# A change to a kernel

A Trainium2 kernel in raw Bass. Each change is traced through the code before it is run; then its result is given, and at the end why.

## The inputs

From the reference program:

~~~python
kernel_name = 'mk_adaln_d1_jaxref_r4_9f3fa3'
~~~

The reference program's inputs, by name, type and shape:

~~~text
L0_attn_x: float32 [1, 4096, 256]
L0_attn_mem: float32 [64, 256]
L0_attn_wq: float32 [256, 256]
L0_attn_wk: float32 [256, 256]
L0_attn_wv: float32 [256, 256]
L0_attn_wo: float32 [256, 256]
L0_attn_w1: float32 [1024, 256]
L0_attn_b1: float32 [1024]
L0_attn_w2: float32 [256, 1024]
L0_attn_b2: float32 [256]
L0_attn_lin1: float32 [256, 256]
L0_attn_lin2: float32 [256, 256]
L0_attn_alpha: float32 []
L0_attn_theta: float32 []
L0_ffn_wg: float32 [64, 256]
L0_ffn_shared_w1: float32 [1536, 256]
L0_ffn_shared_w2: float32 [256, 768]
L0_ffn_expert_w1: float32 [64, 1536, 256]
L0_ffn_expert_w2: float32 [64, 256, 768]
L0_c: float32 [1, 256]
L0_wmod: float32 [256, 1536]
~~~

## The kernel

This version passes the check below. Parts that the changes do not touch are left out, as marked.

~~~python
import math
from contextlib import ExitStack
import concourse.bass as bass
from concourse import mybir
F32 = mybir.dt.float32
F32R = mybir.dt.float32r
BF16 = mybir.dt.bfloat16
I32 = mybir.dt.int32
U32 = mybir.dt.uint32
ALU = mybir.AluOpType
ACT = mybir.ActivationFunctionType
AX = mybir.AxisListType.X
P = 128
D = 256
DC = D // P
HID = 1024
HC = HID // P
HEADS = 4
DH = D // HEADS
MEM = 64
TOKENS = 4096
TILES = TOKENS // P
CH = 512
TPC = CH // P
CHUNKS = TOKENS // CH
E = 64
# ... lines 27 to 32 left out
QUAD = 4
# ... lines 34 to 37 left out
NEG = -1e30
# ... lines 39 to 43 left out
def wait_past(engine, sem, value):
    if isinstance(value, int) and value <= 0:
        return
    engine.wait_ge(sem, value)
def wait_apart(engine, sem, value, passed):
    engine.wait_ge(sem, value)
    engine.sem_inc(passed, 1)
def flat(a):
    names = "abcd"[:len(a.shape) - 1]
    return a.rearrange(f"p {' '.join(names)} -> p ({' '.join(names)})")
# ... lines 54 to 70 left out
def inverse_sqrt(dve, done, calls, y, var, t, part=range(RSQRT_OPS)):
# ... lines 72 to 85 left out
UNIT = 32
ROW_BYTES = -(-ROW * 4 // UNIT) * UNIT
def to_line(nc, where, name, used):
    over = used % LINE
    if over:
        where.enter_context(nc.sbuf_tensor(name, [P, (LINE - over) // 4], F32))
def shared_buffers(nc, ctx, inner):
    def sb(where, name, shape, dt=F32):
        return where.enter_context(nc.sbuf_tensor(name, shape, dt))
    return {
        "mod": sb(ctx, "mod", [P, 6, D]),
# ... lines 97 to 100 left out
        "w1T": [sb(inner, f"w1T_{part}", [P, DC, HID], F32R) for part in ("high", "low")],
        "small": sb(inner, "small", [P, SHIFT // 4]),
        "w2T": [sb(inner, f"w2T_{part}", [P, HC, D], F32R) for part in ("high", "low")],
        "b1c": sb(inner, "b1c", [P, HC]),
        "b2c": sb(inner, "b2c", [P, DC]),
        "pair": [sb(inner, f"pair_{part}", [P, HC, P], F32R) for part in ("high", "low")],
# ... lines 107 to 111 left out
def memory_stage(nc, T, buf, psum, S):
    with ExitStack() as ctx:
        def sb(name, shape, dt=F32):
            return ctx.enter_context(nc.sbuf_tensor("a_" + name, shape, dt))
        def split(name, shape):
            return sb(name + "_high", shape, F32R), sb(name + "_low", shape, F32R)
        w1T, w2T, mod, ident, b1c, b2c = (buf[k] for k in ("w1T", "w2T", "mod", "ident", "b1c", "b2c"))
        alpha = sb("alpha", [P, 1])
        theta = sb("theta", [P, 1])
        keep = sb("keep", [P, 1])
        step = sb("step", [P, 1])
# ... lines 123 to 125 left out
        slot_id = sb("slot_id", [P, 2], I32)
# ... lines 127 to 136 stand in the diff
        with ExitStack() as at_first:
            wqk_raw = at_first.enter_context(nc.sbuf_tensor("a_wqk", [P, 2, DC, D], F32))[:]
        wqk = wqk_high, sb("wqk_low", [P, 2, DC, D], F32R)
        to_line(nc, ctx, "a_line", SHIFT)
        woT = sb("woT", [P, DC, D])
# ... lines 142 to 155 stand in the diff
        xms = [split(f"xms{q}", [P, D]) for q in range(4)]
# ... lines 157 to 161 left out
        logit = sb("logit", [P, HEADS, P])
# ... lines 163 to 165 left out
        swa = sb("swa", [P, D])
# ... lines 167 to 169 left out
        gp = sb("gp", [P, HID])
# ... lines 171 to 176 left out
        with ExitStack() as at_first:
            raw = [at_first.enter_context(nc.sbuf_tensor(f"a_raw{i}", [P, HID], F32))[:] for i in range(8)]
        dzs = [split(f"dz{p}", [P, HID]) for p in range(2)]
# ... lines 180 to 186 stand in the diff
        def bank(b, n=CH):
            return psum[b][:, 0:n]
# ... lines 189 to 192 left out
        def halves(w):
            a = w[:].rearrange("p a b -> p (a b)")
            return a[:, 0:HID], a[:, HID:2 * HID]
        def mm(out, lhsT, rhs, first, last):
            return nc.tensor.matmul(out, lhsT, rhs, start=first, stop=last, skip_group_check=True)
        LAST = TILES
# ... lines 199 to 206 left out
        def ahead(n):
            return not isinstance(n, int) or n + 2 <= LAST
        slots = T["slots"].rearrange("(e r) d -> r e d", e=E)
        CLEARED = E // (TILES // 2)
        def known(n, least):
            return not isinstance(n, int) or n >= least
        x_rows = T["x"]
        x_chunks = T["x"].rearrange("(c t p) d -> c p t d", p=P, t=TPC)
        block = ctx.enter_context(nc.Block())
        @block.sync
# ... lines 217 to 241 stand in the diff
            sp.wait_ge(S("stats"), 1)
# ... lines 243 to 252 stand in the diff
                    sp.wait_ge(S("xT"), n + 1)
                    sp.dma_start(T["xT"][bass.ds((n - 1) * P, P), :], flat(xT[:])).then_inc(S("xT_out"), 16)
# ... lines 255 to 258 left out
            def clear_slots(i):
                part = bass.ds(i * CLEARED, CLEARED)
                for half, rows in enumerate((P, CAP_B)):
# ... lines 262 to 268 stand in the diff
            load_chunk(4)
# ... lines 270 to 278 stand in the diff
                    .then_inc(S("spare_out"), 16)
# ... lines 280 to 298 left out
        def _(pool):
# ... lines 300 to 307 left out
            pool.tensor_copy(xm[0][:], x_in[0][:]).then_inc(S("xm"), 1)
# ... lines 309 to 326 left out
            pool.iota(slot_id[:, 1:2], pattern=[[0, 1]], base=TOKENS + P, channel_multiplier=1).then_inc(S("slot_id"), 1)
# ... lines 328 to 338 stand in the diff
                    pool.wait_ge(S("dz_low"), 2 * LAST + 2)
# ... lines 340 to 348 stand in the diff
                        wait_apart(pool, S("s_mm"), n, S("passed_pool"))
                    for part in kT:
                        ins = pool.tensor_copy(part[:, :, 0, :], part[:, :, 2, :].bitcast(F32))
                    ins.then_inc(S("k_kept"), 1)
                pool.wait_ge(S("xm_high"), n + 1)
                wait_past(pool, S("dW_mm"), 4 * n - 8)
                pool.tensor_tensor(xms[q][1][:], xm[q % 2][:], xms[q][0][:].bitcast(F32), ALU.subtract)\
                    .then_inc(S("xm_low"), 1)
                if known(n, 2):
# ... lines 358 to 371 stand in the diff
                pool.wait_ge(S("om"), n + 1)
                pool.wait_ge(S("h"), n + 1)
                pool.tensor_tensor(om[:], h[:], om[:], ALU.mult).then_inc(S("h_om"), 1)
# ... lines 375 to 382 stand in the diff
                if known(n, 1) and not known(n, 2):
                    pool.wait_ge(S("stats"), 4)
# ... lines 385 to 389 left out
        def _(act):
            act.wait_ge(S("cond_in"), 16)
            act.activation(cond_s[:], cond[:], ACT.Sigmoid).then_inc(S("cond_s"), 1)
            def weight_high(name, raw, high):
                act.wait_ge(S(name), 16)
                act.copy(high, raw).then_inc(S("w_high"), 1)
            def turned(n, p):
                act.wait_ge(S("xT_mm"), n + 1)
                if not known(n, 2):
                    wait_past(act, S("k_mm"), n)
                wait_past(act, S("xT_out"), (n - 1) * 16)
                act.copy(flat(xT[:]), bank(6, D)).then_inc(S("xT"), 1)
                wait_past(act, S("z_mm"), 2 * n - 2)
                act.copy(xTs[0][:, :, 1 - p, :], bank(6, D).rearrange("p (c t) -> p c t", c=DC)).then_inc(S("xT_high"), 1)
# ... lines 404 to 428 left out
            def dz_high(m, pm):
                if m is LAST:
                    act.wait_ge(S("dW1_even"), 1)
                else:
                    wait_past(act, S("dW_mm"), 4 * m - 4 * pm)
                if not known(m, 1):
                    act.wait_ge(S("mod_mm"), 3)
                    act.wait_ge(S("stats"), 5)
                elif not known(m, 2):
                    act.wait_ge(S("stats"), CHUNKS)
                for g in range(2):
# ... lines 440 to 450 stand in the diff
                       .then_inc(S("q_high"), 1)
                    act.copy(kT[0][:, :, 2, :], psum[0][:, D:2 * D].rearrange("p (c t) -> p c t", c=DC))\
                       .then_inc(S("k_high"), 1)
                elif p:
                    act.wait_ge(S("q_mm"), pairs + 1)
                    act.wait_ge(S("s_mm"), n)
                    act.activation(flat(qT[0][:]), bank(0), ACT.Copy, scale=Q_SCALE).then_inc(S("q_high"), 1)
                    act.wait_ge(S("k_mm"), pairs + 2)
                    act.wait_ge(S("k_kept"), pairs + 1)
# ... lines 460 to 469 stand in the diff
                    act.copy(v[:, p, :], bank(1, D)).then_inc(S("v"), 1)
                    error_high(n - 1, 1 - p)
                act.wait_ge(S("xm"), n + 1)
                wait_past(act, S("dW_mm"), 4 * n - 8)
# ... lines 474 to 476 left out
                if not known(n, 1):
                    act.wait_ge(S("ones"), 1)
                act.activation(table[:], ones[:, 0:1], ACT.Exp)
                act.wait_ge(S("npeak"), n + 1)
                for s in range(HEADS):
# ... lines 482 to 495 stand in the diff
                    normalise(n + 2, p, pairs + 1 + p)
# ... lines 497 to 499 left out
                for g in range(2):
                    act.wait_ge(S("hT_mm"), 2 * n + g + 1)
                    wait_past(act, S("pred_mm"), n)
# ... lines 503 to 535 stand in the diff
            error_high(LAST, 0)
            act.wait_ge(S("xT_first"), 16)
            act.wait_ge(S("pred_mm"), LAST + 1)
            act.copy(flat(hT[0][:]), first_xT(buf)).then_inc(S("xT_first_high"), 1)
            dz_high(LAST, 0)
            for j in range(4):
                act.wait_ge(S("dW"), 4 * (LAST - 1) + j + 1)
                k, part = j // 2, slice((j % 2) * CH, (j % 2 + 1) * CH)
# ... lines 544 to 549 left out
        def _(dve):
            def weight_low(i, raw, pair):
                dve.wait_ge(S("w_high"), i)
                dve.tensor_tensor(pair[1], raw, pair[0].bitcast(F32), ALU.subtract).then_inc(S("w_low"), 1)
            def statistics(c):
                dve.wait_ge(S(f"x_pre{c}"), 16)
                wait_past(dve, S("moments"), c)
                for t in range(TPC):
                    ins = dve.bn_stats(stats[:, t, :], x_pre[c][:, t, :])
                ins.then_inc(S("stats"), 1)
                dve.wait_ge(S("stats"), c + 1)
                for t in range(TPC):
                    ins = dve.bn_aggr(moments[:, c * TPC + t, :], stats[:, t, :])
                ins.then_inc(S("moments"), 1)
            dve.wait_ge(S("cond_s"), 1)
            dve.tensor_tensor(cond_s[:], cond_s[:], cond[:], ALU.mult).then_inc(S("cond_silu"), 1)
            dve.wait_ge(S("cond_silu"), 1)
            dve.wait_ge(S("ones"), 1)
# ... lines 568 to 576 stand in the diff
                inverse_sqrt(dve, S("rstd"), call, rstd[:, cols], moments[:, cols, 1], half[:, cols], part)
                if part[-1] == RSQRT_OPS - 1:
                    dve.scalar_tensor_tensor(out=offset[:, cols], in0=moments[:, cols, 0], scalar=-1.0, in1=rstd[:, cols],
                                             op0=ALU.mult, op1=ALU.mult).then_inc(S("offset"), 1)
            def modulate(n, p):
                dve.wait_ge(S("xn"), n)
                xn = psum[6][:, D:2 * D]
                dve.tensor_tensor(xn, xn, mod[:, 1, :], ALU.mult).then_inc(S("xm_scaled"), 1)
                wait_past(dve, S("xT_mm"), n - 1)
                wait_past(dve, S("xm_low"), n - 1)
                dve.wait_ge(S("xm_scaled"), n)
                dve.tensor_tensor(xm[p][:], xn, mod[:, 0, :], ALU.add).then_inc(S("xm"), 1)
            def turned_low(n, p):
                dve.wait_ge(S("xT_high"), n + 1)
                wait_past(dve, S("z_mm"), 2 * n - 2)
                dve.tensor_tensor(xTs[1][:, :, 1 - p, :], bank(6, D).rearrange("p (c t) -> p c t", c=DC),
                                  xTs[0][:, :, 1 - p, :].bitcast(F32), ALU.subtract)\
                   .then_inc(S("xT_low"), 1)
            def error_low(m, pm):
# ... lines 596 to 601 stand in the diff
                dve.tensor_tensor(flat(eT[1][:]), bank(2, D), flat(eT[0][:]).bitcast(F32), ALU.subtract)\
                   .then_inc(S("eT_low"), 1)
            def grad_z(m):
                dve.wait_ge(S("gp"), m + 1)
                wait_past(dve, S("dz_high"), 2 * m)
                wait_past(dve, S("dz_low"), 2 * m)
                wait_past(dve, S("dz_sum"), m)
                for g in range(2):
                    dve.wait_ge(S("dh_mm"), 2 * m + g + 1)
                    dve.tensor_tensor(dz[:, g * CH:(g + 1) * CH], bank((7, 0)[g]), gp[:, g * CH:(g + 1) * CH],
                                      ALU.mult).then_inc(S("dz"), 1)
            def grad_z_low(m, pm):
                for g in range(2):
                    dve.wait_ge(S("dz_high"), 2 * m + g + 1)
                    c = slice(g * CH, (g + 1) * CH)
                    dve.tensor_tensor(dzs[pm][1][:, c], dz[:, c], dzs[pm][0][:, c].bitcast(F32), ALU.subtract)\
                       .then_inc(S("dz_low"), 1)
            def gather_dW(b, into, banks, js=range(4)):
                for j in js:
                    part = into[:, j // 2, (j % 2) * CH:(j % 2 + 1) * CH]
                    dve.wait_ge(S("dW_mm"), 4 * b + j + 1)
# ... lines 623 to 630 stand in the diff
                turned = bank(1).rearrange("p (s i) -> p s i", s=HEADS)
                dve.tensor_tensor(probT[:, :, p, :], turned, own_T[:].unsqueeze(1).to_broadcast([P, HEADS, P]), ALU.mult)\
                   .then_inc(S("probT"), 1)
                dve.wait_ge(S("probT"), 2 * n + 1)
                dve.tensor_tensor(probT[:, :, 1 - p, :], turned, probT[:, :, p, :], ALU.subtract).then_inc(S("probT"), 1)
            def body(n, q, pairs):
# ... lines 637 to 645 left out
                elif p:
# ... lines 647 to 650 left out
                    dve.tensor_tensor(kT[1][:, :, 1:3, :], bank(3).rearrange("p (c t j) -> p c t j", c=DC, t=2),
                                      kT[0][:, :, 1:3, :].bitcast(F32), ALU.subtract).then_inc(S("qk"), 1)
                if first:
                    for k in range(DC):
# ... lines 655 to 663 stand in the diff
                for b in range(2):
                    if not first:
                        wait_apart(dve, S("previous"), 2 * n - 1 + b, S("passed_dve"))
                    dve.copy_predicated(logit[:, 2 * b:2 * b + 2, seen], chosen, scores_of(b, 1)[:, :, seen]).then_inc(S("picked"), 1)
# ... lines 668 to 672 left out
                for g in range(2):
                    dve.wait_ge(S("z_mm"), 2 * n + g + 1)
                    wait_past(dve, S("h"), n)
# ... lines 676 to 748 stand in the diff
                dve.scalar_tensor_tensor(out=e[:], in0=bank(7, D), scalar=step[:, 0:1], in1=b2row[:],
                                         op0=ALU.mult, op1=ALU.add).then_inc(S("pred"), 1)
# ... lines 751 to 757 left out
                dve.wait_ge(S("h_high"), n + 1)
# ... lines 759 to 770 stand in the diff
            grad_z(LAST)
            grad_z_low(LAST, 0)
            def w1_low(j):
                k, part = j // 2, slice((j % 2) * CH, (j % 2 + 1) * CH)
# ... lines 775 to 782 left out
            for b, at in ((b1c, slice(0, HC)), (b2c, slice(HC, HC + DC))):
# ... lines 784 to 790 stand in the diff
            def modulations(js):
                pe.wait_ge(S("cond_w"), 1)
                for j in js:
                    pe.wait_ge(S(f"wmod_in{j}"), 16)
                    for k in range(DC):
                        ins = mm(bank(MOD_BANK[j]), cond_w[:, k, :], wmod[j][:, k, :], k == 0, k == DC - 1)
                    ins.then_inc(S("mod_mm"), 1)
            def turn(out, src):
                return nc.tensor.transpose(out, src, ident[:])
            def turn_x(n, p):
                pe.wait_ge(S("xm"), n + 1)
                wait_past(pe, S("zb"), 2 * n - 2 if known(n, 2) else 2 * n)
                for k in range(DC):
                    ins = turn(psum[6][:, k * P:(k + 1) * P], xm[p][:, k * P:(k + 1) * P])
# ... lines 805 to 810 stand in the diff
                    turn(psum[2][:, k * P:(k + 1) * P], e[:, k * P:(k + 1) * P])
                for k in range(DC):
                    ins = turn(psum[2][:, D + k * P:D + (k + 1) * P], swa[:, k * P:(k + 1) * P])
                ins.then_inc(S("eT_mm"), 1)
# ... lines 815 to 821 stand in the diff
                                       cut(w2n, slice(None), k, slice(g * CH, (g + 1) * CH)), k == 0, k == DC - 1)
# ... lines 823 to 825 left out
                pe.wait_ge(S("h_low"), b + len(tiles))
# ... lines 827 to 845 left out
            def gradient(n, q):
                if q % 2 == 0:
                    part = gradient_w2(n - 2, (0, 1), (1, 2, 3, 4))
                else:
                    part = gradient_w1(n - 2, ((q + 1) % 4, (q + 2) % 4), (1, 2, 3, 4))
# ... lines 851 to 874 left out
            def queries_and_keys(n):
# ... lines 876 to 881 stand in the diff
                        for k in range(DC):
                            ins = mm_split(nc, psum[at][:, c * D:(c + 1) * D],
                                           cut(wqk, slice(None), part, k, slice(c * P, (c + 1) * P)),
                                           [flat(a[:, k, :, :]) for a in xTs], k == 0, k == DC - 1)
                    ins.then_inc(S(done), 1)
# ... lines 887 to 895 left out
            def body(n, q, pairs):
                first = not known(n, 1)
                p = q % 2
                if first:
                    pe.wait_ge(S("wqk_in"), 16)
                    pe.wait_ge(S("xT"), 1)
                    for j in range(4):
                        for k in range(DC):
# ... lines 904 to 915 stand in the diff
                pe.wait_ge(S("qk"), pairs_done(q, pairs))
# ... lines 917 to 923 left out
                if first:
# ... lines 925 to 936 stand in the diff
# ... lines 937 to 941 left out
                for g in range(2):
# ... lines 943 to 946 left out
                    ins.then_inc(S("hT_mm"), 1)
                if first:
                    turn_x(1, 1)
# ... lines 950 to 956 stand in the diff
# ... lines 957 to 963 left out
                if first:
                    pe.wait_ge(S("mod_copied"), 1)
                for k in range(HC):
# ... lines 967 to 984 stand in the diff
                for j in range(4):
                    ins = mm_split(nc, bank(3 + j),
                                   cut(xms[at], slice(None), slice((j // 2) * P, (j // 2 + 1) * P)),
# ... lines 988 to 1030 left out
def token_stage(nc, ctx, T, buf, psum, S):
    def sb(name, shape, dt=F32):
        return ctx.enter_context(nc.sbuf_tensor("b_" + name, shape, dt))
    def split(name, shape):
        return sb(name + "_high", shape, F32R), sb(name + "_low", shape, F32R)
    w1T, w2T, mod, ident, b1c, b2c = (buf[k] for k in ("w1T", "w2T", "mod", "ident", "b1c", "b2c"))
# ... lines 1037 to 1044 left out
    before = sb("before", [P, P], BF16)
# ... lines 1046 to 1051 left out
    hidden = buf["early"][:].rearrange("p (j n) -> p j n", j=HC)
    om = sb("om", [P, TPC, D])
# ... lines 1054 to 1069 left out
    stats = sb("stats", [P, TPC, 6])
# ... lines 1071 to 1082 left out
    def bank(b, n=CH):
        return psum[b][:, 0:n]
# ... lines 1085 to 1104 left out
    x_rows = T["x"].rearrange("(c t p) d -> p (c t) d", p=P, t=TPC)
# ... lines 1106 to 1115 left out
    LAST = CHUNKS - 1
# ... lines 1117 to 1130 left out
            sp.dma_start(x[:], x_rows[:, tiles(c), :]).then_inc(S("x_in"), 16)
# ... lines 1132 to 1134 left out
        for cols, raw in s1_raw:
# ... lines 1136 to 1179 left out
        def scatter(c, row, index, ks, done, step=None):
# ... lines 1181 to 1241 left out
        def body(c, after, more, p=None):
# ... lines 1243 to 1448 left out
        def body(c, after, more, p=None):
# ... lines 1450 to 1528 left out
        def shared_up(c, banks, step, blocks=range(2 * FC)):
# ... lines 1530 to 1601 left out
        def body(c, after, last=False, begun=0):
# ... lines 1603 to 1653 left out
        body(LAST, True, last=True)
# ... lines 1655 to 1673 left out
def expert_stage(nc, ctx, T, buf, held, psum, S, B):
    def sb(name, shape, dt=F32):
        return ctx.enter_context(nc.sbuf_tensor("c_" + name, shape, dt))
    def split(name, shape):
        return sb(name + "_high", shape, F32R), sb(name + "_low", shape, F32R)
    mod, ident = buf["mod"], buf["ident"]
# ... lines 1680 to 1695 left out
    y_rest = [sb(f"y_rest{p}", [P, D]) for p in range(2)]
    token_rest = [sb(f"token_rest{q}", [REST, 2]) for q in range(RING)]
    row, index = held
    H = FC // 2
# ... lines 1700 to 1714 left out
    def quad_of(q, i):
        return i * (RING // QUAD) + q // QUAD
    def groups_of(n):
        return min(n // QUAD, QUADS - 1) + 1 + (n >= E - 2)
# ... lines 1719 to 1731 left out
    def sync(sp):
# ... lines 1733 to 1735 left out
        def step(n, q, i):
# ... lines 1737 to 1766 left out
    def scalar(act):
# ... lines 1768 to 1776 left out
        def step(n, q, i):
# ... lines 1778 to 1794 left out
    def vector(dve):
        def low(out, raw, high):
# ... lines 1797 to 1804 left out
        def g_low(n, q, g):
            part = slice(g * H, (g + 1) * H)
# ... lines 1807 to 1820 left out
        def step(n, q, i):
# ... lines 1822 to 1842 left out
    def gpsimd(pool):
        last_row = pool.to_reg(TOKENS + CAP - 1)
        def add(rows, token):
            pool.indirect_dma_start(
                out=T["out"], out_offset=bass.IndirectOffsetOnAxis(ap=token, axis=0),
# ... lines 1848 to 1863 stand in the diff
            wait_apart(pool, S(at), count, S("passed_pool"))
# ... lines 1865 to 1879 left out
    def tensor(pe):
        def turn_x(n, q, i):
# ... lines 1882 to 1926 left out
        def step(n, q, i):
# ... lines 1928 to 1949 left out
def build(nc, T):
    with ExitStack() as ctx:
        psum = [ctx.enter_context(nc.psum_tensor(f"bank{b}", [P, CH], F32)) for b in range(8)]
# ... lines 1953 to 2021 left out
    T = {k: nc.dram_tensor("in_" + k, v.shape, mybir.dt.from_np(v.dtype), kind="ExternalInput").ap()
         for k, v in arrays.items()}
# ... lines 2024 to 2030 left out
~~~

## The check

Each version is built for the chip and then run in the instruction-level simulator with its race detector on. The run must end, and the outputs must be finite and agree with the reference within bounds. A version can fail by a data race, a semaphore race, a deadlock, NaN or inf, wrong values, a read of memory that it has not written, or a refusal by the build. The simulator fills memory that was never written with NaN and refuses most reads of bytes that still belong to an earlier tile.

## Change 1, to the kernel above

~~~diff
--- before.py
+++ after.py
@@ -127,10 +127,12 @@
         half = sb("half", [P, TILES])
         offset = sb("offset", [P, TILES])
         table = sb("table", [P, 1])
+        ones = sb("ones", [P, 1])
+        stats = sb("stats", [P, TPC, 6])
         small = buf["small"]
         rstd = small[:, 0:TILES]
         npeak, psums, prec = (small[:, TILES + a * HEADS:TILES + (a + 1) * HEADS] for a in range(3))
-        odd = 4 * UNIT + 2 * UNIT + 81 * UNIT + UNIT + 2 * P + UNIT
+        odd = 4 * UNIT + 2 * UNIT + 81 * UNIT + UNIT + 2 * P + UNIT + UNIT + 3 * UNIT
         to_line(nc, ctx, "a_shift", odd - SHIFT)
         wv = split("wv", [P, DC, D])
         wqk_high = sb("wqk_high", [P, 2, DC, D], F32R)
@@ -142,14 +144,12 @@
         w2n = split("w2n", [P, DC, HID])
         b1row = sb("b1row", [P, HID])
         b2row = sb("b2row", [P, D])
-        ones = sb("ones", [P, 1])
         own = sb("own", [P, P], I32)
         own_T = sb("own_T", [P, P])
         dW1T = sb("dW1T", [P, DC, HID])
         dW2 = sb("dW2", [P, DC, HID])
         dz_sum = sb("dz_sum", [P, HID])
         om, dz, zb, sg = (buf["early"][:, p * HID:(p + 1) * HID] for p in range(4))
-        stats = sb("stats", [P, TPC, 6])
         moments = sb("moments", [P, TILES, 2])
         x_in = [sb(f"x_in{p}", [P, D]) for p in range(2)]
         xm = [sb(f"xm{p}", [P, D]) for p in range(2)]
@@ -180,7 +180,7 @@
         hsp = [split(f"h{p}", [P, HID]) for p in range(2)]
         dz_raw, h_raw, w2T_raw = raw[2:4], raw[6:8], raw[4:6]
         wmod = [a.rearrange("p (k n) -> p k n", k=DC) for a in raw[0:3]]
-        MOD_BANK = (7, 0, 6)
+        MOD_BANK = (7, 0, 2)
         wv_raw = h[:, 0:DC * D].rearrange("p (k n) -> p k n", k=DC)
         x_pre = [a.rearrange("p (t d) -> p t d", t=TPC)
                  for a in (dz_raw[1], h_raw[0], h_raw[1], dz_sum[:], raw[1], dz_raw[1], dz_raw[0], dz_raw[1])]
@@ -217,25 +217,27 @@
         def _(sp):
             def load_chunk(c):
                 sp.dma_start(x_pre[c], x_chunks[c]).then_inc(S(f"x_pre{c}"), 16)
+            sp.dma_start(wqk_raw, T["wqkT"]).then_inc(S("wqk_in"), 16)
             sp.dma_start(x_in[0][P - MEM:P, :], T["mem"]).then_inc(S("mem_in"), 16)
             sp.dma_start(cond[:], T["c"]).then_inc(S("cond_in"), 16)
-            sp.dma_start(wqk_raw, T["wqkT"]).then_inc(S("wqk_in"), 16)
             load_chunk(0)
             for k in range(DC):
                 sp.dma_start(dW1T[:, k, :], T["w1T"][:, k, :]).then_inc(S(f"w1_in{k}"), 16)
             sp.dma_start(wv_raw, T["wvT"]).then_inc(S("wv_in"), 16)
             sp.dma_start(b1row[:], T["b1row"]).then_inc(S("b1row_in"), 16)
             sp.dma_start(wmod[0], T["wmod"][:, :, 0:CH]).then_inc(S("wmod_in0"), 16)
+            sp.dma_start(x_in[1][:], x_rows[0:P, :]).then_inc(S("x_in1"), 16)
+            sp.dma_start(wmod[1], T["wmod"][:, :, CH:2 * CH]).then_inc(S("wmod_in1"), 16)
             for k in range(2):
                 sp.dma_start(w2T_raw[k], T["w2T"].rearrange("p k n -> p (k n)")[:, k * HID:(k + 1) * HID])\
                   .then_inc(S(f"w2T_in{k}"), 16)
-            sp.dma_start(x_in[1][:], x_rows[0:P, :]).then_inc(S("x_in1"), 16)
             for name, into in (("alpha", alpha), ("theta", theta)):
                 sp.dma_start(into[:], T[name]).then_inc(S("rates_in"), 16)
-            for j in (1, 2):
-                sp.dma_start(wmod[j], T["wmod"][:, :, j * CH:(j + 1) * CH]).then_inc(S(f"wmod_in{j}"), 16)
+            sp.dma_start(wmod[2], T["wmod"][:, :, 2 * CH:3 * CH]).then_inc(S("wmod_in2"), 16)
             sp.dma_start(woT[:], T["woT"]).then_inc(S("wo_in"), 16)
             sp.dma_start(b2row[:], T["b2row"]).then_inc(S("b2row_in"), 16)
+            sp.wait_ge(S("xm"), 1)
+            sp.dma_start(x_in[0][:], x_rows[P:2 * P, :]).then_inc(S("x_in0"), 16)
             sp.dma_start(dW2[:], T["w2n"]).then_inc(S("w2n_in"), 16)
             for c in range(1, 4):
                 load_chunk(c)
@@ -243,10 +245,9 @@
             for name, into in (("b2c", b2c), ("b1c", b1c)):
                 sp.dma_start(into[:], T[name]).then_inc(S("small_in"), 16)
             def step(n, p):
-                sp.wait_ge(S("xn"), n) if known(n, 1) else sp.wait_ge(S("xm"), 1)
+                sp.wait_ge(S("xn"), n)
                 sp.dma_start(x_in[p][:], x_rows[bass.ds((n + 1) * P, P), :]).then_inc(S(f"x_in{p}"), 16)
-                if known(n, 1):
-                    keep_xT(n + 1)
+                keep_xT(n + 1)
                 keep_swaT(n - 1)
             def keep_xT(n):
                 if known(n, 1):
@@ -262,7 +263,6 @@
                     sp.dma_start(slots[half * P:half * P + rows, part, :],
                                  fill[0:rows, half, :].unsqueeze(1).to_broadcast([rows, CLEARED, ROW]))\
                         .then_inc(S("slots_out"), 16)
-            step(0, 0)
             load_chunk(5)
             keep_xT(1)
             sp.wait_ge(S("mod_mm"), 2)
@@ -270,9 +270,9 @@
             step(1, 1)
             sp.wait_ge(S("mod_mm"), 3)
             load_chunk(6)
+            step(2, 0)
             sp.wait_ge(S("stats"), 6)
             load_chunk(7)
-            step(2, 0)
             sp.wait_ge(S("fill"), 1)
             for half, rows in enumerate((P, CAP_B)):
                 sp.dma_start(T["out"][TOKENS + half * P:TOKENS + half * P + rows, :], fill[0:rows, half, 0:D])\
@@ -328,11 +328,9 @@
             pool.wait_ge(S("slot_id"), 1)
             pool.wait_ge(S("fill_zero"), 1)
             pool.tensor_copy(fill[:, :, D + E:ROW].bitcast(I32), slot_id[:].unsqueeze(2)).then_inc(S("fill"), 1)
-            def weight_low(i, name, raw, pair):
+            def weight_low(i, name, raw, high, low):
                 pool.wait_ge(S("w_high"), i)
-                pool.tensor_tensor(flat(pair[1][:]), flat(raw[:] if raw is not wqk_raw else raw),
-                                   flat(pair[0][:]).bitcast(F32), ALU.subtract)\
-                    .then_inc(S(name), 1)
+                pool.tensor_tensor(low, raw, high.bitcast(F32), ALU.subtract).then_inc(S(name), 1)
             def sums(m):
                 pool.wait_ge(S("dz"), 2 * m + 2)
                 if m is LAST:
@@ -340,9 +338,6 @@
                 wait_past(pool, S("dz_sum"), m)
                 pool.tensor_tensor(dz_sum[:], dz_sum[:], dz[:], ALU.add).then_inc(S("dz_sum"), 1)
             def body(n, q, pairs):
-                if known(n, 1) and not known(n, 2):
-                    pool.wait_ge(S("probT_mm"), 1)
-                    pool.memset(logit[:, :, 0:P - MEM], -NEG).then_inc(S("unseen"), 1)
                 if q % 2 == 0 and n is not LAST:
                     wait_apart(pool, S("qk"), pairs + 1, S("passed_pool"))
                     if known(n, 1):
@@ -358,14 +353,20 @@
                     if not known(n, 3):
                         pool.wait_ge(S("d_zero"), 1)
                     sums(n - 2)
-                if not known(n, 1):
-                    pool.wait_ge(S("k_mm"), 1)
-                    weight_low(4, "wqk_low", wqk_raw, wqk)
                 pool.wait_ge(S("prec"), n + 1)
                 pool.tensor_tensor(prob[:], prob[:], prec.unsqueeze(2).to_broadcast([P, HEADS, P]),
                                    ALU.mult).then_inc(S("prob"), 1)
+                if not known(n, 1):
+                    pool.wait_ge(S("probT_mm"), 1)
+                    pool.memset(logit[:, :, 0:P - MEM], -NEG).then_inc(S("unseen"), 1)
+                    for k in range(2):
+                        weight_low(4 + k, "w2_low", w2T_raw[k], halves(w2T[0])[k], halves(w2T[1])[k])
+                    weight_low(6, "wqk_low", flat(wqk_raw), flat(wqk[0][:]), flat(wqk[1][:]))
+                    for k in range(4):
+                        part = slice(k * CH, (k + 1) * CH)
+                        weight_low(7, "w2n_low", flat(dW2[:])[:, part], flat(w2n[0][:])[:, part], flat(w2n[1][:])[:, part])
                 pool.wait_ge(S("sg"), n + 1)
-                if known(n, 1):
+                if known(n, 2):
                     wait_past(pool, S("hT_mm"), 2 * n)
                     wait_past(pool, S("h_low"), n)
                     pool.tensor_tensor(h[:], zb[:], sg[:], ALU.mult).then_inc(S("h"), 1)
@@ -375,8 +376,6 @@
                 pool.wait_ge(S("h_om"), n + 1)
                 wait_past(pool, S("dz"), 2 * n)
                 pool.tensor_tensor(gp[:], om[:], sg[:], ALU.add).then_inc(S("gp"), 1)
-                if not known(n, 1):
-                    weight_low(7, "w2n_low", dW2, w2n)
                 pool.wait_ge(S("e"), n + 1)
                 wait_past(pool, S("e_sum"), n)
                 pool.tensor_tensor(e_sum[:], e_sum[:], e[:], ALU.add).then_inc(S("e_sum"), 1)
@@ -440,11 +439,23 @@
                     act.wait_ge(S("dz"), 2 * m + g + 1)
                     act.copy(dzs[pm][0][:, g * CH:(g + 1) * CH], dz[:, g * CH:(g + 1) * CH])\
                        .then_inc(S("dz_high"), 1)
+            def hidden_high(n, p):
+                act.wait_ge(S("h"), n + 1)
+                wait_past(act, S("dW_mm"), 4 * n - 4 - 4 * p)
+                if not known(n, 1):
+                    act.wait_ge(S("w2_low"), 2)
+                elif not known(n, 2):
+                    act.wait_ge(S("stats"), 3)
+                act.copy(hsp[p][0][:], h[:]).then_inc(S("h_high"), 1)
+            def keep_modulation(j):
+                act.wait_ge(S("mod_mm"), j + 1)
+                act.copy(flat(mod[:, 2 * j:2 * j + 2, :]), bank(MOD_BANK[j])).then_inc(S("mod_kept"), 1)
             def kept(w):
                 act.activation(flat(w[:]), flat(w[:]), ACT.Copy, scale=keep[:, 0:1]).then_inc(S("kept"), 1)
             def body(n, q, pairs):
                 p = q % 2
                 if not known(n, 1):
+                    weight_high("w1_in0", dW1T[:, 0, :], w1T[0][:, 0, :])
                     act.wait_ge(S("k_mm"), 1)
                     act.wait_ge(S("kv_zero"), 1)
                     act.activation(qT[0][:, :, 1, :], bank(0, D).rearrange("p (c t) -> p c t", c=DC), ACT.Copy, scale=Q_SCALE)\
@@ -460,10 +471,8 @@
                     act.copy(kT[0][:, :, 1:3, :], bank(3).rearrange("p (c t j) -> p c t j", c=DC, t=2))\
                        .then_inc(S("k_high"), 1)
                 if not known(n, 1):
-                    for k in range(DC):
-                        weight_high(f"w1_in{k}", dW1T[:, k, :], w1T[0][:, k, :])
+                    weight_high("w1_in1", dW1T[:, 1, :], w1T[0][:, 1, :])
                     weight_high("wv_in", flat(wv_raw), flat(wv[0][:]))
-                    weight_high("wqk_in", flat(wqk_raw), flat(wqk[0][:]))
                 if known(n, 1):
                     act.wait_ge(S("v_mm"), n + 1)
                     wait_past(act, S("o_mm"), n)
@@ -482,14 +491,14 @@
                     ins = act.activation(prob[:, s, :], logit[:, s, :], ACT.Exp, bias=npeak[:, s:s + 1], scale=-1.0,
                                          accum_out=psums[:, s:s + 1])
                 ins.then_inc(S("prob_exp"), 1)
+                act.wait_ge(S("zb"), 2 * n + 2)
+                wait_past(act, S("gp"), n)
+                act.activation(sg[:], zb[:], ACT.Sigmoid).then_inc(S("sg"), 1)
+                if known(n, 1):
+                    act.activation(om[:], zb[:], ACT.Sigmoid, scale=-1.0).then_inc(S("om"), 1)
                 if not known(n, 1):
                     act.wait_ge(S("v_mm"), n + 1)
                     act.copy(v[:, p, :], bank(1, D)).then_inc(S("v"), 1)
-                act.wait_ge(S("zb"), 2 * n + 2)
-                wait_past(act, S("gp"), n)
-                act.activation(sg[:], zb[:], ACT.Sigmoid).then_inc(S("sg"), 1)
-                act.activation(om[:], zb[:], ACT.Sigmoid, scale=-1.0).then_inc(S("om"), 1)
-                if not known(n, 1):
                     act.wait_ge(S("offset"), 1)
                     normalise(1, 1, 1)
                 elif ahead(n):
@@ -503,33 +512,35 @@
                     act.copy(flat(hT[0][:, 4 * g:4 * g + 4, :]), bank(3 + g)).then_inc(S("hT_high"), 1)
                 if not known(n, 1):
                     turned(1, 1)
+                    weight_high("wqk_in", flat(wqk_raw), flat(wqk[0][:]))
                     normalise(2, 0, 1)
+                    weight_high("w2n_in", flat(dW2[:]), flat(w2n[0][:]))
+                    act.wait_ge(S("b2row_in"), 16)
+                    act.wait_ge(S("rates"), 1)
+                    act.activation(b2row[:], b2row[:], ACT.Copy, scale=step[:, 0:1]).then_inc(S("b2row"), 1)
+                    keep_modulation(1)
+                    turned(2, 0)
                 elif ahead(n):
                     turned(n + 2, p)
+                if known(n, 2):
+                    dz_high(n - 1, 1 - p)
                 if known(n, 1):
-                    dz_high(n - 1, 1 - p)
-                act.wait_ge(S("h"), n + 1)
-                wait_past(act, S("dW_mm"), 4 * n - 4 - 4 * p)
-                if not known(n, 1):
-                    act.wait_ge(S("w_low"), 5)
-                elif not known(n, 2):
-                    act.wait_ge(S("stats"), 3)
-                act.copy(hsp[p][0][:], h[:]).then_inc(S("h_high"), 1)
-                if not known(n, 1):
-                    weight_high("w2n_in", flat(dW2[:]), flat(w2n[0][:]))
-                    act.wait_ge(S("rates"), 1)
-                    act.wait_ge(S("w_low"), 2)
-                    kept(dW1T)
-                elif not known(n, 2):
-                    act.wait_ge(S("w2n_low"), 1)
+                    hidden_high(n, p)
+                if known(n, 1) and not known(n, 2):
+                    act.wait_ge(S("w2n_low"), 4)
                     kept(dW2)
                 act.wait_ge(S("swa_mm"), n + 1)
                 wait_past(act, S("eT_mm"), n)
-                wait_past(act, S("e"), n)
                 act.copy(swa[:], psum[7][:, D:2 * D]).then_inc(S("swa"), 1)
                 if not known(n, 1):
-                    turned(2, 0)
-                if known(n, 2) and not known(n, 3):
+                    hidden_high(0, 0)
+                    keep_modulation(2)
+                    act.activation(om[:], zb[:], ACT.Sigmoid, scale=-1.0).then_inc(S("om"), 1)
+                elif not known(n, 2):
+                    dz_high(0, 0)
+                elif not known(n, 3):
+                    act.wait_ge(S("w_low"), 2)
+                    kept(dW1T)
                     act.wait_ge(S("offset"), 2)
             turned(0, 0)
             tiles(act, body)
@@ -568,9 +579,6 @@
             for k in range(DC):
                 ins = dve.tensor_scalar(cond_w[:, k, :], ones[:].to_broadcast([P, P]), cond_s[:, k:k + 1], None, ALU.mult)
             ins.then_inc(S("cond_w"), 1)
-            def modulation(j):
-                dve.wait_ge(S("mod_mm"), j + 1)
-                dve.tensor_copy(flat(mod[:, 2 * j:2 * j + 2, :]), bank(MOD_BANK[j])).then_inc(S("mod_copied"), 1)
             def deviations(call, chunks, part=range(RSQRT_OPS)):
                 cols = slice(chunks[0] * TPC, (chunks[-1] + 1) * TPC)
                 dve.wait_ge(S("moments"), chunks[-1] + 1)
@@ -596,6 +604,7 @@
                 dve.wait_ge(S("e_high"), m + 1)
                 dve.tensor_tensor(es[pm][1][:], e[:], es[pm][0][:].bitcast(F32), ALU.subtract)\
                    .then_inc(S("e_low"), 1)
+            def turned_error_low(m):
                 dve.wait_ge(S("eT_high"), m + 1)
                 wait_past(dve, S("dh_mm"), 2 * m)
                 dve.wait_ge(S("swaT"), m + 1)
@@ -623,8 +632,15 @@
                     wait_past(dve, S("dW"), 4 * b + j - 7)
                     dve.tensor_tensor(part, part, bank(banks[j]), ALU.add).then_inc(S("dW"), 1)
             def less_swa():
-                return dve.scalar_tensor_tensor(out=e[:], in0=swa[:], scalar=theta[:, 0:1], in1=e[:],
+                return dve.scalar_tensor_tensor(out=e[:], in0=psum[7][:, D:2 * D], scalar=theta[:, 0:1], in1=e[:],
                                                 op0=ALU.mult, op1=ALU.add)
+            def hidden(n):
+                dve.wait_ge(S("sg"), n + 1)
+                if known(n, 1):
+                    dve.wait_ge(S("hT_mm"), 2 * n)
+                    dve.wait_ge(S("h_low"), n)
+                    dve.wait_ge(S("h_om"), n)
+                dve.tensor_tensor(h[:], zb[:], sg[:], ALU.mult).then_inc(S("h"), 1)
             def part_prob(n, p):
                 dve.wait_ge(S("probT_mm"), n + 1)
                 wait_past(dve, S("o_mm"), n)
@@ -655,9 +671,9 @@
                         weight_low(1 + k, dW1T[:, k, :], (w1T[0][:, k, :], w1T[1][:, k, :]))
                     dve.wait_ge(S("masks"), 1)
                 else:
-                    error_low(n - 1, 1 - p)
-                    if not known(n, 2):
-                        modulation(2)
+                    if known(n, 2):
+                        error_low(n - 1, 1 - p)
+                    turned_error_low(n - 1)
                 seen = slice(P - MEM if first else 0, P)
                 chosen = own[:, seen].unsqueeze(1).to_broadcast([P, DC, P - seen.start])
                 wait_apart(dve, S("s_mm"), n + 1, S("passed_dve"))
@@ -676,73 +692,73 @@
                     wait_past(dve, S("om"), n)
                     dve.tensor_tensor(zb[:, g * CH:(g + 1) * CH], bank(5 + g), b1row[:, g * CH:(g + 1) * CH], ALU.add)\
                        .then_inc(S("zb"), 1)
+                if known(n, 1) and not known(n, 2):
+                    error_low(0, 0)
                 if known(n, 2) and not known(n, 3):
+                    statistics(5)
                     statistics(6)
-                    statistics(7)
                 dve.wait_ge(S("prob_exp"), n + 1)
                 wait_past(dve, S("prob"), n)
                 dve.reciprocal(prec, psums).then_inc(S("prec"), 1)
-                if known(n, 1) and not known(n, 2):
-                    statistics(4)
                 if first:
                     deviations(0, (0,), range(6, RSQRT_OPS))
-                    modulation(0)
+                    dve.wait_ge(S("mod_mm"), 1)
+                    dve.tensor_copy(flat(mod[:, 0:2, :]), bank(MOD_BANK[0])).then_inc(S("mod_copied"), 1)
+                    hidden(0)
                     dve.wait_ge(S("mod_copied"), 1)
                     dve.tensor_scalar(mod[:, 1, :], mod[:, 1, :], 1.0, None, ALU.add).then_inc(S("mod_scale"), 1)
-                    dve.wait_ge(S("sg"), 1)
-                    dve.tensor_tensor(h[:], zb[:], sg[:], ALU.mult).then_inc(S("h"), 1)
                     dve.wait_ge(S("mod_scale"), 1)
-                if known(n, 2):
+                    modulate(1, 1)
+                    part_prob(0, 0)
+                elif not known(n, 2):
+                    grad_z(0)
+                    hidden(1)
+                    part_prob(1, 1)
+                    modulate(3, 1)
+                else:
                     if not known(n, 3):
+                        dve.wait_ge(S("kept"), 1)
+                    elif not known(n, 4):
                         dve.wait_ge(S("kept"), 2)
                     gather_dW(n - 2, dW1T if p else dW2, (1, 2, 3, 4))
-                if first:
-                    modulate(1, 1)
-                elif ahead(n):
-                    modulate(n + 2, p)
-                if known(n, 2):
+                    if ahead(n):
+                        modulate(n + 2, p)
                     part_prob(n, p)
-                if not first:
                     grad_z(n - 1)
-                if not known(n, 2):
-                    part_prob(n, p)
                 for g in range(2):
-                    if first:
-                        weight_low(5 + g, w2T_raw[g], (halves(w2T[0])[g], halves(w2T[1])[g]))
                     dve.wait_ge(S("hT_high"), 2 * n + g + 1)
                     wait_past(dve, S("pred_mm"), n)
                     dve.tensor_tensor(flat(hT[1][:, 4 * g:4 * g + 4, :]), bank(3 + g),
                                       flat(hT[0][:, 4 * g:4 * g + 4, :]).bitcast(F32), ALU.subtract)\
                        .then_inc(S("hT_low"), 1)
                 if first:
-                    modulation(1)
+                    turned_low(1, 1)
                     dve.wait_ge(S("rates_in"), 32)
                     dve.tensor_scalar(keep[:], alpha[:], -1.0, 1.0, ALU.mult, ALU.add)
                     dve.tensor_scalar(step[:], theta[:], -1.0, None, ALU.mult).then_inc(S("rates"), 1)
+                    statistics(1)
+                elif known(n, 2) and not known(n, 3):
+                    statistics(7)
                 dve.wait_ge(S("o_mm"), n + 1)
                 wait_past(dve, S("swa_mm"), n)
                 wait_past(dve, S("swaT_out"), (n - 1) * 16)
                 dve.tensor_copy(flat(oT[:]), bank(5, D)).then_inc(S("oT"), 1)
                 if first:
-                    turned_low(1, 1)
+                    modulate(2, 0)
+                    turned_low(2, 0)
                 elif ahead(n):
                     turned_low(n + 2, p)
-                if not first:
+                if known(n, 2):
                     grad_z_low(n - 1, 1 - p)
                 if first:
-                    statistics(1)
-                    modulate(2, 0)
-                    for c in (2, 3):
-                        statistics(c)
-                    dve.wait_ge(S("b2row_in"), 16)
+                    dve.wait_ge(S("b2row"), 1)
                     dve.wait_ge(S("rates"), 1)
-                    dve.tensor_scalar(b2row[:], b2row[:], step[:, 0:1], None, ALU.mult).then_inc(S("b2row"), 1)
-                    dve.wait_ge(S("b2row"), 1)
                 elif not known(n, 2):
-                    statistics(5)
+                    statistics(3)
+                    statistics(4)
                 elif not known(n, 3):
                     deviations(1, range(1, CHUNKS))
-                dve.wait_ge(S("swa"), n + 1)
+                dve.wait_ge(S("swa_mm"), n + 1)
                 wait_past(dve, S("eT_mm"), n)
                 wait_past(dve, S("e_low"), n)
                 wait_past(dve, S("e_sum"), n)
@@ -759,12 +775,15 @@
                 dve.tensor_tensor(hsp[p][1][:], h[:], hsp[p][0][:].bitcast(F32), ALU.subtract)\
                    .then_inc(S("h_low"), 1)
                 if first:
-                    turned_low(2, 0)
+                    statistics(2)
+                elif not known(n, 2):
+                    grad_z_low(0, 0)
             turned_low(0, 0)
             statistics(0)
             deviations(0, (0,), range(6))
             tiles(dve, body)
             error_low(LAST, 0)
+            turned_error_low(LAST)
             dve.wait_ge(S("xT_first_high"), 1)
             dve.tensor_tensor(flat(hT[1][:]), first_xT(buf), flat(hT[0][:]).bitcast(F32), ALU.subtract)\
                .then_inc(S("xT_first_low"), 1)
@@ -784,7 +803,7 @@
                 dve.scalar_tensor_tensor(out=b[:], in0=b[:], scalar=keep[:, 0:1], in1=psum[3][:, at],
                                          op0=ALU.mult, op1=ALU.add).then_inc(S("b_new"), 1)
             dve.wait_ge(S("b_new"), 2)
-            dve.wait_ge(S("w_low"), 9)
+            dve.wait_ge(S("w_low"), 7)
         @block.tensor
         def _(pe):
             pe.wait_ge(S("ident"), 1)
@@ -805,6 +824,9 @@
                 ins.then_inc(S("xT_mm"), 1)
             def turn_error(m):
                 pe.wait_ge(S("e"), m + 1)
+                pe.wait_ge(S("swa"), m + 1)
+                if not known(m, 1):
+                    pe.wait_ge(S("mod_kept"), 2)
                 if known(m, 2):
                     pe.wait_ge(S("dW"), 4 * m - 6)
                 for k in range(DC):
@@ -815,7 +837,7 @@
             def backward(m):
                 pe.wait_ge(S("eT_low"), m + 1)
                 if not known(m, 1):
-                    pe.wait_ge(S("w2n_low"), 1)
+                    pe.wait_ge(S("w2n_low"), 4)
                 for g in range(2):
                     for k in range(DC):
                         ins = mm_split(nc, bank((7, 0)[g]), cut(eT, slice(None), k, slice(None)),
@@ -876,6 +898,7 @@
                 pe.wait_ge(S("xT_low"), n + 2)
                 if not known(n, 2):
                     pe.wait_ge(S("wqk_low"), 1)
+                    pe.wait_ge(S("mod_kept"), 1)
                 wait_past(pe, S("dz"), 2 * n - 2)
                 for part, at, done in ((0, 0, "q_mm"), (1, 3, "k_mm")):
                     for c in range(DC):
@@ -904,12 +927,12 @@
                             ins = mm(psum[0][:, j * P:(j + 1) * P], wqk_raw[:, j // 2, k, (j % 2) * P:(j % 2 + 1) * P],
                                      xT[:, k, :], k == 0, k == DC - 1)
                     ins.then_inc(S("k_mm"), 1)
-                elif p:
+                elif p and known(n, 2):
                     queries_and_keys(n)
                 if not first:
                     values(n, p)
                 if known(n, 1) and not known(n, 2):
-                    modulations((2,))
+                    queries_and_keys(n)
                 if not first:
                     hidden_layer(n, p, 0, (0, 1))
                     turn_error(n - 1)
@@ -925,12 +948,10 @@
                     for k in range(DC):
                         pe.wait_ge(S("w_low"), k + 1)
                         hidden_layer(n, p, 0, (k,))
-                if known(n, 1) and not known(n, 2):
-                    pe.wait_ge(S("mod_copied"), 3)
                 hidden_layer(n, p, 1, (0, 1))
                 if first:
                     values(n, p)
-                    modulations((0,))
+                    modulations((0, 1))
                 if known(n, 2):
                     gradient(n, q)
                     turn_prob(n)
@@ -950,7 +971,7 @@
                 elif ahead(n):
                     turn_x(n + 2, p)
                 if first:
-                    modulations((1,))
+                    modulations((2,))
                 pe.wait_ge(S("probT"), 2 * n + 2)
                 pe.wait_ge(S("v"), n + 1)
                 for c in range(DC):
@@ -967,18 +988,17 @@
                     if k % 4 == 0:
                         pe.wait_ge(S("hT_low"), 2 * n + k // 4 + 1)
                         if first:
-                            pe.wait_ge(S("w_low"), 4 + k // 4)
+                            pe.wait_ge(S("w2_low"), k // 4 + 1)
                     ins = mm_split(nc, bank(7, D), cut(hT, slice(None), k, slice(None)),
                                    cut(w2T, slice(None), k, slice(None)), k == 0, k == HC - 1)
                 ins.then_inc(S("pred_mm"), 1)
                 if first:
+                    turn_x(2, 0)
                     pe.wait_ge(S("wo_in"), 16)
                 pe.wait_ge(S("oT"), n + 1)
                 for k in range(DC):
                     ins = mm(psum[7][:, D:2 * D], oT[:, k, :], woT[:, k, :], k == 0, k == DC - 1)
                 ins.then_inc(S("swa_mm"), 1)
-                if first:
-                    turn_x(2, 0)
             turn_x(0, 0)
             tiles(pe, body)
             def last_w1(at, t, first, last):
@@ -1848,16 +1868,16 @@
                 in_=rows, in_offset=None, bounds_check=last_row, oob_is_err=True,
                 compute_op=ALU.add).then_inc(S("added"), 16)
         def step(n, q, i):
-            if q % QUAD == 0 and not isinstance(n, int):
+            p, j = q // QUAD, q % QUAD
+            if j == 0 or isinstance(n, int) and n == E - 2:
+                wait_apart(pool, S("y_rest"), groups_of(n) if isinstance(n, int) else quad_of(q, i) + 1, S("passed_pool"))
+            wait_apart(pool, S("y"), n + 1, S("passed_pool"))
+            wait_apart(pool, S(f"token_in{q}"), (i + 1) * 16, S("passed_pool"))
+            if j == 0 and not isinstance(n, int):
+                pool.drain()
+            if not isinstance(n, int) or n > 0:
                 wait_apart(pool, S("added"), n * 32, S("passed_pool"))
-                pool.drain()
-            else:
-                wait_past(pool, S("added"), n * 32)
-            p, j = q // QUAD, q % QUAD
-            wait_apart(pool, S("y_rest"), groups_of(n) if isinstance(n, int) else quad_of(q, i) + 1, S("passed_pool"))
-            wait_apart(pool, S("y"), n + 1, S("passed_pool"))
             add(y[q][:], x[q][:, D + E:ROW].bitcast(U32))
-            wait_apart(pool, S(f"token_in{q}"), (i + 1) * 16, S("passed_pool"))
             add(y_rest[p][quarter(j), :], token_rest[q][:, 1:2].bitcast(U32))
         last_slot = pool.to_reg(E * CAP - 1)
         def level(k, at, count):
~~~

### Trace

1. Hunks in order.
 - `ones` and `stats` move into the early region and `odd` grows by 4 UNIT. `MOD_BANK[2]` goes from bank 6 to bank 2.
 - sync: `wqk_raw` loads first, and the second `x_in[0]` load follows `xm >= 1`. `step(0,0)` goes, and `step(2,0)` moves ahead of the `stats >= 6` wait.
 - gpsimd: new `weight_low`. The w2, wqk and w2n low parts are now made here (`w2_low`, `wqk_low`, `w2n_low` up to 4), and the memset of `logit` moves. `h` for n = 0, 1 goes to vector.
 - scalar: new `hidden_high` and `keep_modulation` (`mod_kept`). `om(0)` is late, `dz_high(0,0)` comes in body 1, and `kept` runs dW2 first.
 - vector: new `hidden` and `turned_error_low`. `less_swa` reads `psum[7][:, D:2*D]`, statistics are reordered, and `swa` becomes `swa_mm`.
 - tensor: `mod_kept`, `swa` and `w2_low` waits, earlier `modulations((0, 1))`, and moved `turn_x(2,0)` and `queries_and_keys(1)`.
 - expert gpsimd: waits regrouped before the two adds.

2. Space. `ones` is 4 bytes, padded to one UNIT. `stats` is 4·6·4 = 96 bytes, or 3 UNIT. `odd` adds exactly UNIT + 3·UNIT, and both buffers only change place. Growth is padding at most.

3. `w_high` numbering. Scalar makes w1 (1, 2) and wv (3). The wqk conversion has moved after `turned(1,1)` and w2n follows it. Gpsimd uses 4 and 5 for w2, 6 for wqk and 7 for w2n. The scalar line converting w2T is left out. The old indices 5 and 6 for w2 after wqk at 4 fit its becoming 4 and 5. The final `w_low` was 3 + 2 + 4 = 9; with w2 moved it is 3 + 4 = 7, matching `dve.wait_ge(S("w_low"), 7)`.

4. Is `wqk_raw` overwritten while tensor reads it? The raw buffer was allocated in a closed stack just before `wqk_low`, so they may share bytes. The removed `pool.wait_ge(S("k_mm"), 1)` guarded that. Scalar waits `k_mm >= 1` at the start of body 0, before its sixth `w_high`, and gpsimd waits `w_high >= 6`. The order is carried through scalar.

5. Overlays, assuming the dzs and hsp pairs lie over `raw[0..7]` in order.
 - `hidden_high(0,0)` over the w2T raw bytes waits `w2_low >= 2`. `hidden_high(1,1)`, whose pair lies over chunks 1 and 2, waits `stats >= 3`, reached by `statistics(2)` at the end of vector body 0.
 - `statistics(3)` and `statistics(4)` run in vector body 1 ahead of the `swa_mm` wait.
 - `dz_high(1,1)` waits `stats >= 8`. `statistics(7)` is in body 2 after `hT_low`. Its load follows `step(2,0)`, which needs `xn >= 2`, xT 3 and swaT 1. Those come from scalar in body 1 and early body 2, before that `dz_high`, so no cycle forms.
 - `dz_sum` holds chunk 3, and gpsimd still waits `stats >= 4` at the end of body 1.

6. Body 0 walked for a hang.
 - Vector `hidden(0)` needs `sg`, which needs `zb >= 2`, already issued. `modulate(1,1)` needs `xn >= 1`; scalar normalises after its copy of v.
 - Tensor runs `turn_x(1,1)`, modulation 2, then o and pred, with pred on `w2_low`. Gpsimd reaches w2 after `probT_mm >= 1`, which needs `prob`.
 - `turn_x(2,0)` follows pred and needs xm 3. Vector gives it after `oT`, and `o_mm` precedes pred.
 - Scalar `turned(2,0)` waits `xT_mm >= 3`, `xT_out >= 16` (`keep_xT(1)` on sync) and `z_mm >= 2`; mod 1 was issued earlier. `turned_low(2,0)` then runs. Nothing circles.

7. Does `turned(2,0)` overwrite xTs slot 1 before `values(0)` has read it? `z_mm >= 2` alone would not say. Transpose 3 is issued after `values(0)`, and the Trainium skill's TensorE page has matmuls complete in program order, so `xT_mm >= 3` covers it.

8. Body 1. `queries_and_keys(1)` writes bank 0, where modulation 1 lay; `mod_kept >= 1` guards it. `turn_error(0)` writes bank 2, where modulation 2 lay; `mod_kept >= 2` guards it. Scalar gives both in body 0, after `hidden_high(0,0)`. Vector zb(1) waits om 1, issued at the end of scalar body 0. `hidden(1)` waits `h_low >= 1`, `hT_mm >= 2` and `h_om >= 1`, covering every printed reader of h. For n >= 2 gpsimd writes h again with its former waits.

9. Accumulators. `kept` 1 is dW2 and `kept` 2 is dW1T. Vector at n = 2 gathers dW2 on `kept >= 1`, and at n = 3 dW1T on `kept >= 2`. `kept(dW2)` waits `w2n_low >= 4`, and four CH slices give four increments. `kept(dW1T)` waits `w_low >= 2`, long met. Whether n = 3 is an integer in `tiles` is left out. If it is not, `prob_exp` of body 3 still comes after `kept(dW1T)` on scalar's strict FIFO.

10. Bank 7 at the end of a body. Tensor writes pred to columns 0:D and swa to D:2D, then increments `swa_mm`. Scalar waits `swa_mm >= n+1` and copies D:2D. Vector now waits the same `swa_mm` and reads bank 7 twice. Formerly vector waited `swa`, after scalar's copy. Both are reads, so no byte can change under either. The Trainium skill's PSUM page does say ScalarE and VectorE reads of one bank and quadrant in the same cycle raise a collision on the chip, and no printed line separates these two. Whether the simulator's detector counts two reads is not shown. The wait on `swa_mm` does keep vector's pred read off the bank during tensor's write. The next tensor write passes through `turn_error`, which now waits both `e` and `swa`.

11. The `swa` buffer. Scalar dropped `wait_past(act, S("e"), n)`. Vector no longer reads `swa`, and its remaining printed reader, the transpose, is covered by `eT_mm >= n`.

12. Expert adds. `y_rest` is awaited at j = 0 and at n = E−2 = 62, the points where `groups_of` rises. For the final pair 62 and 63 the wait at 62 serves both. `token_in` and `added >= 32n` are awaited before both adds, and n = 0 skips only a zero wait.

13. Weighing. Slot reuse, counts and queue orders close on printed lines. The riskiest new access is vector's bank 7 read beside scalar's copy. `swa_mm` orders both after the writer, and `swa` plus `e` order both before the next writer, so only a read-against-read bank overlap is left. A pass is somewhat likelier than not; if it fails, that bank conflict is the first candidate.

Verdict before the run: it passes the check (chance of passing: 60 in 100).

### Result

The version failed with a data race.

~~~text
PsumBankConflict: PSUM bank conflict (core 0): DVE READ(bank7) and the earlier Activation READ(bank7) both use PSUM bank 7, partitions 0-31, and nothing orders them: the earlier instruction is Activation instruction #31 and engine DVE is only synchronized with Activation instructions through #30.
Prior Instruction I-668 : ACT TensorCopy wait:S[a_swa_mm]>=1 out=[dt.float32@a_swa_set:[[256, 128], [1, 256]]] in=[dt.float32@bank7_set+256:[[512, 128], [1, 256]]]  update:S[a_swa]++1
Current Instruction I-1634 : DVE TensorScalarPtr wait:S[a_swa_mm]>=1 out=[dt.float32@a_e_set:[[256, 128], [1, 256]]] in=[dt.float32@bank7_set:[[512, 128], [1, 256]], dt.float32@a_step_set:[[1, 128], [1, 1]], dt.float32@a_b2row_set:[[256, 128], [1, 256]]] op0=AluOpType.mult reverse0=False op1=AluOpType.add reverse1=False apply_transpose=False is_tensor_scalar_addr=False is_scalar_tensor_tensor=True is_tensor_tensor_scan=False negate_second_output=False  update:S[a_pred]++1
~~~

## Trying a fix

Step 10 found it: I-668 is scalar's copy of `psum[7][:, D:2 * D]`, I-1634 vector's `pred`, both released by `swa_mm` 1. Vector is synchronized only through Activation #30, not copy #31. `less_swa` shares the exposure; waiting on `swa` before `pred` orders both.

~~~diff
--- before.py
+++ after.py
@@ -759,5 +759,5 @@
                 elif not known(n, 3):
                     deviations(1, range(1, CHUNKS))
-                dve.wait_ge(S("swa_mm"), n + 1)
+                dve.wait_ge(S("swa"), n + 1)
                 wait_past(dve, S("eT_mm"), n)
                 wait_past(dve, S("e_low"), n)
~~~

Scalar increments `swa` when its copy ends, so both vector reads of bank 7 follow it, and `swa_mm` is implied. Body 0's copy needs `turned(2,0)` and `b2row`, whose vector inputs precede this wait; body 1's needs `stats` 3 and `w2n_low` 4, also earlier, so no cycle appears. Later tensor writes still wait for `e` and `swa`. No space or count changes. A fault hidden behind this one, perhaps on bank 6 or in left-out lines, remains possible. Chance of passing: 77 in 100.

The patched version passed the check.

The pass confirms that the wait on `swa` orders vector's `pred` read behind scalar's copy and brings in no deadlock; the patched version was not run on a chip. It cures the fault. It gives up the overlap of `pred` with that copy, while `less_swa` still reads bank 7 directly. "`less_swa` shares the exposure" rests on its call, which is in left-out lines, likely 751 to 757. The printed lines show no other place to mend.

## Why change 1 failed

The Trainium skill's PSUM page decides the case: two different engines on one PSUM bank and quadrant at once collide, reads against reads and disjoint columns included. Before the change, vector's wait on `swa` put its step on `bank(7, D)` behind scalar's copy.

The fault is real on a chip too when the reads overlap: the page measured ScalarE-read with VectorE-read raising `PSUM_COLLISION`, with readers mostly getting wrong data. This kernel on a chip: not run.

The trace in hindsight. Step 10 went wrong in its judgement. It found the very pair, and wrote "Both are reads, so no byte can change under either", then called it uncertain whether the detector counts two reads. The page it cited settles what a chip does: colliding readers mostly get wrong data. The check's list of failures names a data race but no bank conflict, so how the detector counts two reads was shown only by the run. Step 13 repeated the error by treating "a read-against-read bank overlap" as a leftover doubt and forecasting a pass.

Step 10 also says the `swa_mm` wait keeps vector off the bank during tensor's write; that is true, but concerns another pair.

Step 8 places both `mod_kept` increments after `hidden_high(0,0)`. That is false for the first: `keep_modulation(1)` stands before `turned(2, 0)`, ahead of `hidden_high(0, 0)`, and only `keep_modulation(2)` follows it. That step's result stands. Step 1 says `h` for n = 0 goes to vector, but the removed lines show that vector already made it; only n = 1 moves. It also says that the w2, wqk and w2n low parts are now made on gpsimd; the removed lines show wqk and w2n already made there, so only w2 moves. Step 5 has all signals for `step(2,0)` come from scalar in body 1 and early body 2, but `xn` 2 belongs to `normalise(2, 0, 1)` in body 0, where vector's `modulate(2, 0)` awaits it; the earlier signal adds no cycle. Step 13 says that slot reuse and counts close on printed lines, yet steps 3 and 5 rest in part on a left-out line and on an assumption.

To carry over. When a wait is moved from a consumer's semaphore back to the producer's, list every engine that the producer's increment now releases onto the same PSUM bank and quadrant. Two reads by ScalarE and VectorE of the same PSUM bank and quadrant, even of disjoint columns, need an order.
